# A change to a kernel

A Trainium2 kernel in raw Bass. Each change is traced through the code before it is run; then its result is given, and at the end why.

## The inputs

The reference program's inputs, by name, type and shape:

~~~text
L0_attn_a_x: float32 [2, 1024, 128]
L0_attn_a_time_maa_x: float32 [1, 1, 128]
L0_attn_a_time_maa_w: float32 [1, 1, 128]
L0_attn_a_time_maa_k: float32 [1, 1, 128]
L0_attn_a_time_maa_v: float32 [1, 1, 128]
L0_attn_a_time_maa_r: float32 [1, 1, 128]
L0_attn_a_maa_w1: float32 [128, 128]
L0_attn_a_maa_w2: float32 [4, 32, 128]
L0_attn_a_decay_w1: float32 [128, 64]
L0_attn_a_decay_w2: float32 [64, 128]
L0_attn_a_time_decay: float32 [1, 1, 128]
L0_attn_a_time_faaaa: float32 [1, 16, 1, 1, 8]
L0_attn_a_Wr: float32 [128, 128]
L0_attn_a_Wk: float32 [128, 128]
L0_attn_a_Wv: float32 [128, 128]
L0_attn_a_Wo: float32 [128, 128]
L0_attn_a_ln_g: float32 [128]
L0_attn_a_ln_b: float32 [128]
L0_attn_b_w_qkv: float32 [3072, 128]
L0_attn_b_w_out: float32 [128, 1024]
L0_attn_b_b_out: float32 [128]
L0_ffn_gate_w: float32 [128, 32]
L0_ffn_shared_gate_w: float32 [128, 256]
L0_ffn_shared_up_w: float32 [128, 256]
L0_ffn_shared_down_w: float32 [256, 128]
L0_ffn_routed_gate_w: float32 [32, 128, 256]
L0_ffn_routed_up_w: float32 [32, 128, 256]
L0_ffn_routed_down_w: float32 [32, 256, 128]
~~~

## The kernel

This version passes the check below. Parts that the changes do not touch are left out, as marked.

~~~python
from contextlib import ExitStack
import concourse.bass as bass
from concourse import mybir
F32 = mybir.dt.float32
BF16 = mybir.dt.bfloat16
I32 = mybir.dt.int32
U32 = mybir.dt.uint32
ALU = mybir.AluOpType
ACT = mybir.ActivationFunctionType
AX = mybir.AxisListType.X
P = 128
C = 128
BATCH = 2
SEQ = 1024
TOK = BATCH * SEQ
TILES = TOK // P
CHUNK = 512
CT = CHUNK // P
STEPS = TOK // CHUNK
HALVES = SEQ // CHUNK
EPS = 1e-5
ARENA = 23808
BACK_AT = ARENA - TOK
CREDIT = 1
# ... lines 25 to 29 left out
D_B = 64
PAIRS = HEADS_B * D_B // P
LEVELS = 5
QK = 3 * CHUNK
TILES_B = QK // P
# ... lines 35 to 42 stand in the diff
               ("tile_reset", EXPERTS * TILES), ("slot_no", SLOTS), ("tile_start", TILES),
               ("mask_causal", 32), ("mask_block", 32), ("half", TILES), ("pick", N_A * P)]:
    CONST[_n] = (_at, _w)
    _at += _w
CONST_COLS = _at
class Chain:
    def __init__(self, eng, sem):
        self.eng, self.sem, self.n, self.moving = eng, sem, 0, 0
    def __call__(self, ins):
        ins.then_inc(self.sem, 1)
        self.n += 1
        self.eng.wait_ge(self.sem, self.moving + self.n)
    def enter(self, i, per):
        self.moving, self.start, self.per = i * per, self.n, per
    def leave(self, times):
        assert self.n - self.start == self.per, (self.n - self.start, self.per)
        self.moving, self.n = 0, self.start + self.per * times
def hybrid_block(nc, w, out):
    with ExitStack() as ctx:
        def sb(name, shape, dt=F32):
            return ctx.enter_context(nc.sbuf_tensor(name, shape, dt))
        def sem(name):
            return ctx.enter_context(nc.semaphore(name))
        psum = ctx.enter_context(nc.psum_tensor("psum", [P, 8 * 512], F32))
        bank = [psum[:, i * 512:i * 512 + 512] for i in range(8)]
        experts = sb("experts", [P, EXPERTS * WROW])
        x_tok = sb("x_tok", [P, TOK])
        const = sb("const", [P, CONST["pick"][0]])
        vectors = sb("vectors", [P, 9])
        gate_w = sb("gate_w", [P, EXPERTS])
# ... lines 73 to 78 stand in the diff
        mask_bf, pair_bf = attend_bf[:, 0:P], attend_bf[:, P:2 * P]
        masks = sem("masks")
        stat = sb("stat", [P, 4 * CT])
        arena = sb("arena", [P, ARENA])
        used = [0]
        def carve(n):
            at = used[0]
            used[0] += n
            assert used[0] <= ARENA, used[0]
            return arena[:, at:at + n]
        def constant(name):
            at, width = CONST[name]
# ... lines 91 to 100 stand in the diff
        def tiles_of(ap):
            return ap.rearrange("p (a b) -> p a b", b=C)
        def over(col):
            return col.unsqueeze(2).to_broadcast([P, CT, C])
        mean, var, rstd = (stat[:, CT * i:CT * i + CT] for i in range(3))
        def norm_first(dve, chain, src, centred, square):
# ... lines 107 to 110 left out
            dve.tensor_scalar(var, var, 1.0 / C, EPS, ALU.mult, ALU.add).then_inc(ln_var, 1)
        def norm_last(dve, centred, target, n):
            dve.wait_ge(ln_rstd, n + 1)
            return dve.tensor_tensor(tiles_of(target), tiles_of(centred), over(rstd), ALU.mult)
        def norm(dve, chain, src, centred, square, target, n, free):
# ... lines 116 to 122 stand in the diff
        w2 = carve(C)
        dw1 = carve(DECAY)
        dw2 = carve(C)
        dw2_mean = carve(C)
# ... lines 127 to 142 left out
        s = {n: sem("a_" + n) for n in (
# ... lines 144 to 146 left out
        credited = [s[n] for n in "diag kv xf tf o y_done yn_t yn_copied rkv g diag_in state xs d added".split()]
        def a_pe(pe):
# ... lines 149 to 176 left out
            def project(g, half, n):
# ... lines 178 to 182 left out
                at = (1, 2, 0)[n]
# ... lines 184 to 263 left out
        def a_act(act):
# ... lines 265 to 269 left out
            def copy_x(g, half):
                act.wait_ge(s["xt"], g + 1)
                act.wait_ge(s["xf"], 4 * (g - half) + CREDIT)
                if half:
                    act.wait_ge(s["xs"], g + CREDIT)
                    act.activation(a_x[1][:, 0:1], a_x[0][:, CHUNK:CHUNK + 1], ACT.Copy)
                act.activation(a_x[half][:, 1:CHUNK + 1], XT_BANK[:, :], ACT.Copy).then_inc(s["xs"], 1)
# ... lines 277 to 291 left out
            def copy_y(g, half):
                act.wait_ge(s["yn_t"], g + 1 + CREDIT)
                act.wait_ge(s["o"], g + CREDIT)
                act.activation(a_ynt, XT_BANK[:, :], ACT.Identity, scale=ln_g, bias=ln_b)\
                   .then_inc(s["yn_copied"], 1)
# ... lines 297 to 310 left out
        def a_pool(pool):
# ... lines 312 to 315 left out
            def recurrence(g, half, m):
# ... lines 317 to 320 left out
                pool.tensor_tensor(a_g[m % 2], a_r[half], a_state[:, m, 0:CHUNK], ALU.mult).then_inc(s["g"], 1)
                if m == 3:
                    pool.wait_ge(s["diag"], g + 1 + CREDIT)
                    pool.tensor_tensor(a_diag, a_diag, a_v[half], ALU.mult).then_inc(s["dv"], 1)
            with pool.Fori(0, BATCH) as b:
# ... lines 326 to 334 left out
                for m in range(N_A):
                    recurrence(g1, 1, m)
                    if m == 2:
                        norm_power(pool, 2 * g + 2)
                norm_power(pool, 2 * g + 3)
# ... lines 340 to 345 stand in the diff
            chain(dve.tensor_scalar(dw2[0:DECAY, :].rearrange("p (h n) -> p h n", n=N_A),
                                    dw2_mean[0:DECAY, 0:HEADS_A].unsqueeze(2).to_broadcast([DECAY, HEADS_A, N_A]),
                                    1.0 / N_A, None, ALU.mult))
            chain(dve.tensor_copy(dw2_mean[0:DECAY, :], dw2[0:DECAY, :]))
# ... lines 350 to 355 left out
            i.then_inc(s["weights"], 1)
            dve.wait_ge(loaded_x, 16)
            def norm_x(g, half):
                def free():
                    if half == 0:
                        dve.wait_ge(s["yn_t"], g + CREDIT)
                    else:
                        dve.wait_ge(s["xt"], g)
                norm(dve, chain, tiles_of(x_tok[:, bass.ds(g * CHUNK, CHUNK)]), a_norm[0], a_norm[1], a_norm[2],
                     2 * (g - half) + half, free).then_inc(s["xn"], 1)
            def shift(g, half):
                dve.wait_ge(s["xs"], g + 1 + CREDIT)
# ... lines 368 to 413 left out
            def add_output(g, half):
                dve.wait_ge(s["o"], g + 1 + CREDIT)
                chunk = x_tok[:, bass.ds(g * CHUNK, CHUNK)]
# ... lines 417 to 443 left out
                norm_y_first(g1, 1)
                norm_y_last(g1, 1)
                add_output(g1, 1)
            chain.leave(BATCH)
# ... lines 448 to 747 stand in the diff
        b_q, b_k = carve(QK), carve(QK)
        b_v = [carve(TILES_B * P).rearrange("p (i d) -> p i d", d=P) for _ in range(2)]
        b_s = carve(QK)
        b_max = carve(2 * TILES_B)
        b_e = [carve(QK) for _ in range(2)]
# ... lines 753 to 759 left out
        b_pool, at = [b_x], 0
        scratch = b_v[0].rearrange("p i d -> p (i d)"), b_v[1].rearrange("p i d -> p (i d)")
        for level in range(1, LEVELS + 1):
            width = TOK // 2 ** level
            b_pool.append(scratch[0][:, 0:width] if level == 1 else scratch[1][:, at:at + width])
            at += 0 if level == 1 else width
        h = {n: sem("b_" + n) for n in (
            "xn xt x pooled packed ready proj drained scored subbed turned expd summed y_out z_out divided normed o "
            "acc").split()}
# ... lines 769 to 777 stand in the diff
                filled += [("in", n + 1, j) for j in range(9)]
            if n >= 1:
                filled += [("out", n - 1, j) for j in range(2)]
# ... lines 781 to 783 left out
        S, Y, Z = bank[2:4], bank[4:6], bank[6:8]
# ... lines 785 to 796 left out
        def packed(level, side, dst):
# ... lines 798 to 803 left out
            if level < 4:
                pairs = half.rearrange("p b r (g two k) -> p b r g two k", two=2, k=16)
                to = dst[:, :, level, :, 0:64] if level == 2 else dst[:, :, 3, :, 0:32]
                to = to.rearrange("p b r (g k) -> p b r g k", k=16)
# ... lines 808 to 811 left out
        def places(r, i):
            if i < 8:
                return [(slice(0, 64), lambda a: a[:, 64 * i:64 * i + 64])]
            if i < 11:
                span, first = (2, 4 * (i - 8)) if i < 10 else (4, 0)
# ... lines 817 to 825 left out
        def b_pe(pe):
            with pe.Fori(0, STEPS) as c:
                pe.wait_ge(h["xn"], c + 1)
                pe.wait_ge(h["x"], c + CREDIT)
                for i in range(CT):
                    mm = pe.transpose(bank[0][:, i * P:i * P + P], b_norm[2][:, i * C:i * C + C], ident)
# ... lines 832 to 836 left out
            def bank_free(kind, n, j):
                before = turn_of[kind, n, j] - 2
                if before >= 0:
                    kind, n, j = filled[before]
# ... lines 841 to 974 left out
            def copy_y(n):
                act.wait_ge(h["summed"], 2 * n + 2)
                after(act, h["normed"], n)
                act.activation(b_y, psum[:, 4 * 512:6 * 512], ACT.Copy).then_inc(h["y_out"], 1)
# ... lines 979 to 995 left out
        def b_dve(dve, chain):
# ... lines 997 to 1002 left out
            for c in range(STEPS):
                dve.wait_ge(h["x"], c + 1 + CREDIT)
                two = half_columns(b_x, c).rearrange("p i (n two) -> p i n two", two=2)
                to = b_pool[1][:, c * CHUNK // 2:(c + 1) * CHUNK // 2].rearrange("p (i n) -> p i n", i=8)
# ... lines 1007 to 1013 left out
            x3 = x_tok[:, :].rearrange("p (i c) -> p i c", c=C)
            chain(dve.tensor_tensor(x3, x3, b_bias.unsqueeze(1).to_broadcast([P, TILES, C]), ALU.add))
            def soften(n, part):
                rough = part == ROUGH
                count = part.stop - part.start
                s4 = chunk_of(b_s, part)
                top = (b_max[:, 0:16] if part == FINE else b_max[:, 16:24]).rearrange("p (h i) -> p h i", h=2)
                src = scores_of[:, :, 0:count, :]
# ... lines 1022 to 1029 left out
            def divide(n):
# ... lines 1031 to 1036 left out
                dve.transpose(b_rec, b_rz.unsqueeze(2).to_broadcast([P, SEQ // 32, 32])).then_inc(h["divided"], 1)
                dve.wait_ge(h["divided"], n + 1)
            def gather_out(n):
                for j in range(2):
                    dve.wait_ge(h["o"], 2 * n + j + 1)
                    at = n // PAIRS * SEQ + j * CHUNK
# ... lines 1043 to 1045 left out
            for n in range(0, UNITS + 1):
# ... lines 1047 to 1050 left out
                if n < UNITS:
                    soften(n, ROUGH)
                if n >= 1:
# ... lines 1054 to 1063 stand in the diff
                pool.wait_ge(h["pooled"], STEPS + level - 1)
                for to, part in packed(level, 0, b_even):
                    i = pool.tensor_copy(to, part)
            i.then_inc(h["packed"], 1)
            for n in range(UNITS):
# ... lines 1069 to 1071 left out
                pool.tensor_tensor(b_yn, b_y, b_rec, ALU.mult).then_inc(h["normed"], 1)
        def b_sp(sp):
# ... lines 1074 to 1076 left out
            def out_weights_in(n):
                sp.dma_start(b_wo[n % 2], w["w_out"][n % PAIRS]).then_inc(wo_in[n % 2], 16)
            sp.wait_ge(h["xn"], 1)
            sp.dma_start(b_bias, w["b_out"].to_broadcast([P, C])).then_inc(bias_in, 16)
# ... lines 1081 to 1083 left out
            for n in range(2, UNITS):
                sp.wait_ge(h["proj"], 9 * (n - 2) + 9)
# ... lines 1086 to 1088 left out
        final = sem("final")
# ... lines 1090 to 1093 left out
        later = [(pick, w["constants"][:, CONST["pick"][0]:CONST_COLS]), (gate_w[:, :], w["gate_w"]),
# ... lines 1095 to 1097 left out
        EXPERT_LOADS = 8
        @block.sync
        def _(sp):
            for c in credited:
                sp.sem_inc(c, CREDIT)
            sp.dma_start(tiles_of(x_tok[:, :]), w["x"].rearrange("i p c -> p i c")).then_inc(loaded_x, 16)
            for dst, src in loads:
                sp.dma_start(dst, src).then_inc(loaded, 16)
            for dst, src in later:
                sp.dma_start(dst, src).then_inc(loaded_later, 16)
            for i in range(EXPERT_LOADS):
# ... lines 1109 to 1116 stand in the diff
            for c in range(STEPS):
                sp.wait_ge(final, c + 1)
                sp.dma_start(out[c * CT:c * CT + CT].rearrange("i p c -> p i c"),
                             tiles_of(x_tok[:, c * CHUNK:c * CHUNK + CHUNK])).then_inc(stored, 16)
            sp.wait_ge(stored, 16 * STEPS)
        @block.tensor
        def _(pe):
# ... lines 1124 to 1128 left out
        def _(act):
            act.wait_ge(loaded, LOADS * 16)
            act.wait_ge(masks, 1)
            for n, name in enumerate(("mask_causal", "mask_block")):
                for j in range(4):
                    rows, at = slice(32 * j, 32 * j + 32), 64 * n + j % 2 * 32
# ... lines 1135 to 1145 left out
        def _(pool):
            pool.memset(zeros[:, :], 0.0).then_inc(zero_row, 1)
            pool.memset(ones_bf, 1.0)
            pool.wait_ge(loaded, LOADS * 16)
            pool.tensor_copy(later_bf, constant("later")).then_inc(zero_row, 1)
            pool.memset(mask_bf, -1e30).then_inc(masks, 1)
            a_pool(pool)
# ... lines 1153 to 1160 stand in the diff
            f_dve(dve, chain, 0)
            b_dve(dve, chain)
            f_dve(dve, chain, 1)
            for c in range(STEPS):
                add_experts(dve, 1, c).then_inc(final, 1)
def _constants():
    import numpy as np
    c = np.zeros((P, CONST_COLS), np.float32)
    def put(name, value):
        at, width = CONST[name]
# ... lines 1171 to 1182 left out
    put("tile_start", (P * np.arange(float(TILES)))[None])
# ... lines 1184 to 1188 left out
def kernel(**inputs):
# ... lines 1190 to 1194 left out
    col = lambda v: np.ascontiguousarray(v.reshape(C, 1))
# ... lines 1196 to 1227 left out
~~~

## The check

Each version is built for the chip and then run in the instruction-level simulator with its race detector on. The run must end, and the outputs must be finite and agree with the reference within bounds. A version can fail by a data race, a semaphore race, a deadlock, NaN or inf, wrong values, a read of memory that it has not written, or a refusal by the build. The simulator fills memory that was never written with NaN and refuses most reads of bytes that still belong to an earlier tile.

## Change 1, to the kernel above

~~~diff
--- before.py
+++ after.py
@@ -35,8 +35,12 @@
 EXPERTS = 32
 INNER = 256
 WROW = 2 * INNER + INNER // P * C
-SLOTS = 48
-assert SLOTS >= TOK // P + EXPERTS - 1 and SLOTS % 4 == 0
+SLOT_ROWS = 64
+SLOTS = 64
+RUNS = SLOTS * SLOT_ROWS // P
+ROW = C + 1
+ROUNDER = 2.0 ** 23
+assert SLOTS >= TOK // SLOT_ROWS + EXPERTS - 1 and RUNS % 4 == 0
 CONST = {}
 _at = 0
 for _n, _w in [("ident", P), ("head_ones", P), ("later", P), ("expert_rank", EXPERTS),
@@ -73,6 +77,8 @@
         shared_up = sb("shared_up", [P, 2 * INNER])
         shared_down = sb("shared_down", [P, INNER // P * C])
         zeros = sb("zeros", [P, C])
+        place_col = sb("place_col", [P, 1])
+        spare = sb("spare", [P, RUNS])
         exact_bf = sb("exact_bf", [P, 2 * P], BF16)
         ones_bf, later_bf = exact_bf[:, 0:P], exact_bf[:, P:2 * P]
         attend_bf = sb("attend_bf", [P, 2 * P], BF16)
@@ -91,10 +97,11 @@
             return const[:, at:at + width]
         ident = constant("ident")
         (maa_x, maa_w, maa_k, maa_v, maa_r, t_decay, faaaa, ln_g, ln_b) = (vectors[:, i:i + 1] for i in range(9))
-        sorted_x = nc.dram_tensor("sorted_x", (SLOTS * P, C), F32, kind="Internal").ap()
-        sorted_y = nc.dram_tensor("sorted_y", (SLOTS * P, C), F32, kind="Internal").ap()
+        sorted_x = [nc.dram_tensor(f"sorted_x{k}", (RUNS * P, ROW), F32, kind="Internal").ap() for k in range(2)]
+        y_tok = nc.dram_tensor("y_tok", (TOK + RUNS * P, C), F32, kind="Internal").ap()
         loaded, loaded_later = sem("loaded"), sem("loaded_later")
         loaded_x, loaded_experts = sem("loaded_x"), sem("loaded_experts")
+        ids = sem("ids")
         zero_row, zeroed, stored = sem("zero_row"), sem("zeroed"), sem("stored")
         dve_chain, act_chain, pool_chain = sem("dve_chain"), sem("act_chain"), sem("pool_chain")
         ln_var, ln_rstd = sem("ln_var"), sem("ln_rstd")
@@ -116,7 +123,7 @@
             norm_first(dve, chain, src, centred, square)
             free()
             return norm_last(dve, centred, target, n)
-        def norm_power(pool, n):
+        def norm_power(pool, n, var=var, rstd=rstd):
             pool.wait_ge(ln_var, n + 1)
             pool.tensor_tensor(rstd, var, constant("half")[:, 0:CT], ALU.pow).then_inc(ln_rstd, 1)
         w1 = carve(4 * MIX)
@@ -340,6 +347,11 @@
         def a_dve(dve):
             chain = Chain(dve, dve_chain)
             dve.wait_ge(loaded, LOADS * 16)
+            dve.reduce_sum(place_col[:, 0:1], constant("later"), AX).then_inc(ids, 1)
+            dve.wait_ge(ids, 1)
+            chain(dve.tensor_scalar(place_col[:, 0:1], place_col[:, 0:1], -1.0, -1.0, ALU.mult, ALU.add))
+            chain(dve.tensor_scalar(spare[:, :], constant("slot_no")[:, 0:RUNS], float(P), float(TOK), ALU.mult, ALU.add))
+            dve.tensor_scalar(spare[:, :], spare[:, :], place_col[:, 0:1], None, ALU.add).then_inc(ids, 1)
             chain(dve.memset(a_x[0][:, 0:1], 0.0))
             chain(dve.reduce_sum(dw2_mean[0:DECAY, 0:HEADS_A],
                                  dw2[0:DECAY, :].rearrange("p (h n) -> p h n", n=N_A), AX))
@@ -448,300 +460,302 @@
             dve.wait_ge(s["added"], TOK // CHUNK + CREDIT)
             return chain
         used[0] = 0
-        f_norm = [carve(CHUNK) for _ in range(3)]
-        f_xt = carve(CHUNK)
-        f_xt_all = carve(TOK)
+        f_xs = carve(TILES * ROW).rearrange("p (i c) -> p i c", c=ROW)
+        f_square = carve(CHUNK)
+        f_xt = carve(TOK)
         f_gated = [carve(CHUNK) for _ in range(2)]
         f_h = [carve(CHUNK) for _ in range(2)]
-        f_xs = carve(TOK)
         f_one_hot = sb("one_hot", [P, EXPERTS * TILES], BF16)
+        f_mean, f_var, f_rstd = (carve(TILES) for _ in range(3))
         f_best = carve(TILES)
         f_score = carve(TILES)
         f_pick = [carve(CT * EXPERTS) for _ in range(2)]
-        f_upto, f_ends, f_place = (carve(EXPERTS * TILES) for _ in range(3))
+        f_rank = carve(CT)
+        f_upto, f_place = (carve(EXPERTS * TILES) for _ in range(2))
         f_tiles, f_first, f_upto_slot, f_ones = (carve(EXPERTS) for _ in range(4))
         f_slot_cmp = carve(SLOTS * EXPERTS)
         f_slot_row, f_place_row = carve(SLOTS), carve(TILES)
         f_slot_at, f_row = sb("slot_at", [P, SLOTS], I32), sb("row", [P, TILES], U32)
-        f_gx = [carve(C) for _ in range(4)]
+        f_to = sb("to", [P, RUNS], U32)
+        f_gx = [carve(ROW) for _ in range(4)]
         f_gxt = [carve(P) for _ in range(2)]
         f_sg = [carve(INNER) for _ in range(2)]
         f_sh = [carve(INNER) for _ in range(2)]
         f_sht = [carve(INNER) for _ in range(2)]
         f_gy = [carve(C) for _ in range(4)]
+        f_w = [carve(WROW) for _ in range(4)]
         assert used[0] <= BACK_AT, used[0]
         f_back = arena[:, BACK_AT:ARENA]
         LN_F, LN_B = [2 * STEPS, 4 * STEPS], 3 * STEPS
-        t = {n: sem("f_" + n) for n in (
-            "xn xt xt_copied xs logits shared gated h down best scored rank counts placed rows "
-            "scaled gx_t gxt gu sg sh sh_t sht y y_copied").split()}
+        def after(eng, signal, count):
+            if count > 0:
+                eng.wait_ge(signal, count)
+        signals = ("ids xn xt xt_copied logits best scored scaled counts rank placed rows shared gated h y_shared down "
+                   "gx_t gxt gu sg sh sh_t sht y y_copied to").split()
+        ts = [{n: sem(f"f{k}_{n}") for n in signals} for k in range(2)]
         gathered = [sem(f"f_gathered{c}") for c in range(STEPS)]
-        scattered, slot_in = sem("f_scattered"), [sem(f"f_slot_in{j}") for j in range(4)]
-        slot_out = [sem(f"f_slot_out{j}") for j in range(4)]
-        credited += [t[n] for n in "down y xt xt_copied xs gated h scored gx_t gxt gu sg sh sh_t sht y_copied".split()]
-        credited += slot_out
-        def chunks(eng, stages, last=None, chain=None, per=0):
-            first = -min(d for _, d in stages + [(None, 0)])
-            end = STEPS - 1 - (last is not None)
-            def step(c, stages):
-                for stage, d in stages:
-                    if not isinstance(c, int) or c + d >= 0:
-                        stage(c + d)
-            for c in range(-1, first):
-                step(c, stages)
-            with eng.Fori(first, end) as c:
-                if chain:
-                    chain.enter(c - first, per)
-                step(c, stages)
-            if chain:
-                chain.leave(end - first)
-            if last:
-                step(end, last)
+        scattered, returned = sem("f_scattered"), [sem(f"f_returned{j}") for j in range(4)]
+        slot_in, w_slot = [sem(f"f_slot_in{j}") for j in range(4)], [sem(f"f_w_slot{j}") for j in range(4)]
         def f_pe(pe, k):
-            def turn(c):
-                g = c + STEPS * k
-                pe.wait_ge(t["xn"], g + 1)
-                pe.wait_ge(t["xt_copied"], g + CREDIT)
+            t = ts[k]
+            for c in range(STEPS):
+                pe.wait_ge(t["xn"], c + 1)
+                after(pe, t["xt_copied"], c)
                 for i in range(CT):
-                    mm = pe.transpose(bank[0][:, i * P:i * P + P], f_norm[2][:, i * C:i * C + C], ident)
+                    mm = pe.transpose(bank[0][:, i * P:i * P + P], f_xs[:, c * CT + i, 0:C], ident)
                 mm.then_inc(t["xt"], 1)
-            def logits(c):
-                g = c + STEPS * k
-                pe.wait_ge(t["xt_copied"], g + 1 + CREDIT)
-                if not isinstance(g, int) or c > 0:
-                    pe.wait_ge(t["best"], g)
+                pe.wait_ge(t["xt_copied"], c + 1)
+                after(pe, t["best"], c)
                 for i in range(CT):
-                    mm = pe.matmul(bank[1][:, i * EXPERTS:i * EXPERTS + EXPERTS], f_xt[:, i * P:i * P + P], gate_w[:, :],
-                                   start=True, stop=True)
+                    mm = pe.matmul(bank[1][:, i * EXPERTS:i * EXPERTS + EXPERTS],
+                                   f_xt[:, c * CHUNK + i * P:c * CHUNK + i * P + P], gate_w[:, :], start=True, stop=True)
                 mm.then_inc(t["logits"], 1)
+            pe.wait_ge(t["best"], STEPS)
+            pe.wait_ge(zero_row, 2)
+            pe.matmul(bank[1][:, :], ones_bf, f_one_hot[:, :], start=True, stop=True).then_inc(t["counts"], 1)
+            pe.matmul(bank[0][:, :], later_bf, f_one_hot[:, :], start=True, stop=True).then_inc(t["rank"], 1)
             def shared_in(c):
-                g = c + STEPS * k
-                pe.wait_ge(t["h"], 2 * g + CREDIT)
+                after(pe, t["h"], 2 * c)
                 for n in (0, 2, 1, 3):
-                    pe.matmul(bank[2 + n][:, :], shared_up[:, n * P:n * P + P], f_xt_all[:, bass.ds(c * CHUNK, CHUNK)],
+                    pe.matmul(bank[2 + n][:, :], shared_up[:, n * P:n * P + P], f_xt[:, c * CHUNK:c * CHUNK + CHUNK],
                               start=True, stop=True).then_inc(t["shared"], 1)
             def shared_out(c):
-                g = c + STEPS * k
-                pe.wait_ge(t["h"], 2 * g + 2 + CREDIT)
-                pe.wait_ge(t["down"], g + CREDIT)
+                pe.wait_ge(t["h"], 2 * c + 2)
+                after(pe, t["down"], c)
                 for i in range(CT):
                     for half in range(2):
                         mm = pe.matmul(bank[6][:, i * C:i * C + C], f_h[half][:, i * P:i * P + P],
                                        shared_down[:, half * C:half * C + C], start=(half == 0), stop=(half == 1))
-                mm.then_inc(t["y"], 1)
-            chunks(pe, [(shared_in, 0), (turn, 1), (logits, 1), (shared_out, 0)],
-                   last=[(shared_in, 0), (turn, 1), (logits, 1)])
-            pe.wait_ge(t["best"], STEPS * (k + 1))
-            pe.wait_ge(zero_row, 2)
-            pe.matmul(bank[1][:, :], ones_bf, f_one_hot[:, :], start=True, stop=True).then_inc(t["counts"], 1)
-            pe.matmul(bank[0][:, :], later_bf, f_one_hot[:, :], start=True, stop=True).then_inc(t["rank"], 1)
-            shared_out(STEPS - 2)
-            shared_in(STEPS - 1)
-            shared_out(STEPS - 1)
-            pe.wait_ge(t["rows"], k + 1)
-            pe.wait_ge(t["down"], STEPS * (k + 1) + CREDIT)
+                mm.then_inc(t["y_shared"], 1)
+            for c in range(STEPS):
+                shared_in(c)
+                shared_out(c)
+            pe.wait_ge(t["placed"], 1)
+            pe.wait_ge(t["down"], STEPS)
+            pe.wait_ge(t["rows"], 1)
+            pe.wait_ge(loaded_experts, 16 * EXPERT_LOADS)
             expert_at = {}
-            def find(stage):
-                def load(s, j):
-                    expert_at[stage] = pe.value_load(f_slot_at[0:1, bass.ds(s, 1)], min_val=0,
-                                                     max_val=(EXPERTS - 1) * WROW)
-                return load
-            def turn_in(s, j):
-                n = SLOTS * k + s
-                pe.wait_ge(slot_in[j], 16 * (SLOTS // 4 * k + 1) + 4 * (s - j))
-                pe.wait_ge(t["gxt"], n - 1 + CREDIT)
-                pe.transpose(bank[j % 2][:, 0:P], f_gx[j], ident).then_inc(t["gx_t"], 1)
-            def gate_up(s, j):
-                n = SLOTS * k + s
-                w_up = experts[:, bass.ds(expert_at["up"], 2 * INNER)]
-                pe.wait_ge(t["gxt"], n + 1 + CREDIT)
-                pe.wait_ge(t["sh"], n - 1 + CREDIT)
-                pe.matmul(bank[2 + j % 2][:, :], f_gxt[j % 2], w_up, start=True, stop=True)\
-                  .then_inc(t["gu"], 1)
-            def turn_h(s, j):
-                n = SLOTS * k + s
-                pe.wait_ge(t["sh"], n + 1 + CREDIT)
-                pe.wait_ge(t["sht"], n - 1 + CREDIT)
+            def find(s):
+                expert_at[s] = pe.value_load(f_slot_at[0:1, 2 * s:2 * s + 1], min_val=0, max_val=(EXPERTS - 1) * WROW)
+            def turn_in(s):
+                pe.wait_ge(slot_in[s % 4], 16 * (RUNS // 4 * k + s // 4 + 1))
+                after(pe, t["gxt"], s - 1)
+                pe.transpose(bank[s % 2][:, 0:P], f_gx[s % 4][:, 0:C], ident).then_inc(t["gx_t"], 1)
+            def gate_up(s):
+                pe.wait_ge(t["gxt"], s + 1)
+                after(pe, t["sh"], s - 1)
+                pe.matmul(bank[2 + s % 2][0:64, :], f_gxt[s % 2][:, 0:64], experts[:, bass.ds(expert_at[s], 2 * INNER)],
+                          start=True, stop=True)
+                pe.wait_ge(w_slot[s % 4], 16 * (RUNS // 4 * k + s // 4 + 1))
+                pe.matmul(bank[2 + s % 2][64:P, :], f_gxt[s % 2][:, 64:P], f_w[s % 4][:, 0:2 * INNER],
+                          start=True, stop=True).then_inc(t["gu"], 1)
+            def turn_h(s):
+                pe.wait_ge(t["sh"], s + 1)
+                after(pe, t["sht"], s - 1)
                 for half in range(2):
                     part = slice(half * P, half * P + P)
-                    mm = pe.transpose(bank[4 + j % 2][:, part], f_sh[j % 2][:, part], ident)
+                    mm = pe.transpose(bank[4 + s % 2][:, part], f_sh[s % 2][:, part], ident)
                 mm.then_inc(t["sh_t"], 1)
-            def down(s, j):
-                n = SLOTS * k + s
-                w_down = experts[:, bass.ds(expert_at["down"] + 2 * INNER, 2 * C)]
-                pe.wait_ge(t["sht"], n + 1 + CREDIT)
-                pe.wait_ge(t["y_copied"], n - 1 + CREDIT)
+            def down(s):
+                pe.wait_ge(t["sht"], s + 1)
+                after(pe, t["y_copied"], s - 1)
+                w_down = experts[:, bass.ds(expert_at[s] + 2 * INNER, 2 * C)]
                 for half in range(2):
-                    mm = pe.matmul(bank[6 + j % 2][:, 0:C], f_sht[j % 2][:, half * P:half * P + P],
-                                   w_down[:, half * C:half * C + C], start=(half == 0), stop=(half == 1))
+                    pe.matmul(bank[6 + s % 2][0:64, 0:C], f_sht[s % 2][:, half * P:half * P + 64],
+                              w_down[:, half * C:half * C + C], start=(half == 0), stop=(half == 1))
+                    mm = pe.matmul(bank[6 + s % 2][64:P, 0:C], f_sht[s % 2][:, half * P + 64:half * P + P],
+                                   f_w[s % 4][:, 2 * INNER + half * C:2 * INNER + half * C + C],
+                                   start=(half == 0), stop=(half == 1))
                 mm.then_inc(t["y"], 1)
-            pe.wait_ge(loaded_experts, 16 * EXPERT_LOADS)
-            slots(pe, [(find("up"), 0), (find("down"), -2), (turn_in, 1), (gate_up, 0), (down, -2), (turn_h, -1)])
-        def slots(eng, stages):
-            lead = max(d for _, d in stages)
-            lag = min(d for _, d in stages)
-            first, last = 4, SLOTS - 4
-            def step(s, j):
-                for stage, d in stages:
-                    if isinstance(s, int) and not 0 <= s + d < SLOTS:
-                        continue
-                    stage(s + d, (j + d) % 4)
-            for s in range(-lead, first):
-                step(s, s % 4)
-            with eng.Fori(first // 4, last // 4) as i:
-                for j in range(4):
-                    step(i * 4 + j, j)
-            for s in range(last, SLOTS - lag):
-                step(s, s % 4)
+            for s in range(-1, RUNS + 2):
+                if 0 <= s < RUNS:
+                    find(s)
+                if s + 1 < RUNS:
+                    turn_in(s + 1)
+                if 0 <= s < RUNS:
+                    gate_up(s)
+                if 0 <= s - 2:
+                    down(s - 2)
+                if 0 <= s - 1 < RUNS:
+                    turn_h(s - 1)
         def f_act(act, k):
-            def copy_x(c):
-                g = c + STEPS * k
-                act.wait_ge(t["xt"], g + 1 + CREDIT)
-                if not isinstance(g, int) or g > 0:
-                    act.wait_ge(t["logits"], g)
-                act.activation(f_xt, bank[0][:, :], ACT.Copy)
-                act.activation(f_xt_all[:, bass.ds(c * CHUNK, CHUNK)], bank[0][:, :], ACT.Copy).then_inc(t["xt_copied"], 1)
-            def gate_shared(c):
-                g = c + STEPS * k
+            t = ts[k]
+            for c in range(STEPS):
+                act.wait_ge(t["xt"], c + 1)
+                act.activation(f_xt[:, c * CHUNK:c * CHUNK + CHUNK], bank[0][:, :], ACT.Copy).then_inc(t["xt_copied"], 1)
+            act.wait_ge(t["best"], STEPS)
+            act.activation(f_score, f_best, ACT.Sigmoid).then_inc(t["scored"], 1)
+            for c in range(STEPS):
                 for n in range(2):
-                    act.wait_ge(t["shared"], 4 * g + 2 * n + 1)
-                    act.wait_ge(t["h"], 2 * g + CREDIT)
+                    act.wait_ge(t["shared"], 4 * c + 2 * n + 1)
+                    after(act, t["h"], 2 * (c - 1) + n + 1)
                     act.activation(f_gated[n], bank[2 + n][:, :], ACT.Silu).then_inc(t["gated"], 1)
-            chunks(act, [(gate_shared, 0), (copy_x, 1)])
-            act.wait_ge(t["best"], STEPS * (k + 1))
-            act.activation(f_score, f_best, ACT.Sigmoid).then_inc(t["scored"], 1)
-            gate_shared(STEPS - 1)
-            def copy_in(s, j):
-                n = SLOTS * k + s
-                act.wait_ge(t["gx_t"], n + 1 + CREDIT)
-                act.wait_ge(t["gu"], n - 1 + CREDIT)
-                act.activation(f_gxt[j % 2], bank[j % 2][:, 0:P], ACT.Copy).then_inc(t["gxt"], 1)
-            def gate(s, j):
-                n = SLOTS * k + s
-                act.wait_ge(t["gu"], n + 1 + CREDIT)
-                act.wait_ge(t["sh"], n - 1 + CREDIT)
-                act.activation(f_sg[j % 2], bank[2 + j % 2][:, 0:INNER], ACT.Silu).then_inc(t["sg"], 1)
-            def copy_y(s, j):
-                n = SLOTS * k + s
-                act.wait_ge(t["y"], STEPS * (k + 1) + n + 1 + CREDIT)
-                act.wait_ge(slot_out[j], 16 * (SLOTS // 4) * k + 4 * (s - j) + CREDIT)
-                act.activation(f_gy[j], bank[6 + j % 2][:, 0:C], ACT.Copy).then_inc(t["y_copied"], 1)
-            slots(act, [(copy_in, 1), (gate, 0), (copy_y, -2)])
+            def copy_in(s):
+                act.wait_ge(t["gx_t"], s + 1)
+                after(act, t["gu"], s - 1)
+                act.activation(f_gxt[s % 2], bank[s % 2][:, 0:P], ACT.Copy).then_inc(t["gxt"], 1)
+            def gate(s):
+                act.wait_ge(t["gu"], s + 1)
+                after(act, t["sh"], s - 1)
+                act.activation(f_sg[s % 2], bank[2 + s % 2][:, 0:INNER], ACT.Silu).then_inc(t["sg"], 1)
+            def copy_y(s):
+                act.wait_ge(t["y"], s + 1)
+                after(act, returned[s % 4], 16 * (RUNS // 4 * k + s // 4))
+                act.activation(f_gy[s % 4], bank[6 + s % 2][:, 0:C], ACT.Copy).then_inc(t["y_copied"], 1)
+            for s in range(-1, RUNS + 2):
+                if s + 1 < RUNS:
+                    copy_in(s + 1)
+                if 0 <= s < RUNS:
+                    gate(s)
+                if 0 <= s - 2:
+                    copy_y(s - 2)
+        def part_of(col, c, width=CT):
+            return col[:, c * width:c * width + width]
         def f_dve(dve, chain, k):
-            def norm_chunk(c):
-                g = c + STEPS * k
-                def free():
-                    dve.wait_ge(t["xt"], g + CREDIT)
-                    dve.wait_ge(t["xs"], g + CREDIT)
-                chunk = x_tok[:, bass.ds(c * CHUNK, CHUNK)]
-                norm(dve, chain, tiles_of(chunk), f_norm[0], f_norm[1], f_norm[2], c + LN_F[k], free).then_inc(t["xn"], 1)
+            t = ts[k]
+            dve.tensor_scalar(f_xs[:, :, C], constant("tile_start"), place_col[:, 0:1], None, ALU.add).then_inc(t["ids"], 1)
+            chain(dve.memset(f_ones, 1.0))
+            def over_tiles(col, c):
+                return part_of(col, c).unsqueeze(2).to_broadcast([P, CT, C])
+            def norm_start(c):
+                src = tiles_of(x_tok[:, c * CHUNK:c * CHUNK + CHUNK])
+                to = f_xs[:, c * CT:c * CT + CT, 0:C]
+                chain(dve.reduce_sum(part_of(f_mean, c), src, AX))
+                chain(dve.scalar_tensor_tensor(to, over_tiles(f_mean, c), -1.0 / C, src, ALU.mult, ALU.add))
+                chain(dve.tensor_tensor(tiles_of(f_square), to, to, ALU.mult))
+                chain(dve.reduce_sum(part_of(f_var, c), tiles_of(f_square), AX))
+                dve.tensor_scalar(part_of(f_var, c), part_of(f_var, c), 1.0 / C, EPS, ALU.mult, ALU.add).then_inc(ln_var, 1)
+            def norm_end(c):
+                to = f_xs[:, c * CT:c * CT + CT, 0:C]
+                dve.wait_ge(ln_rstd, LN_F[k] + c + 1)
+                dve.tensor_tensor(to, to, over_tiles(f_rstd, c), ALU.mult).then_inc(t["xn"], 1)
             def route(c):
-                g = c + STEPS * k
-                dve.wait_ge(t["logits"], g + 1)
+                dve.wait_ge(t["logits"], c + 1)
                 logit = bank[1][:, 0:CT * EXPERTS].rearrange("p (i e) -> p i e", e=EXPERTS)
-                best = f_best[:, bass.ds(c * CT, CT)]
-                chain(dve.reduce_max(best, logit, AX))
+                best = part_of(f_best, c)
                 wide = lambda a: a.unsqueeze(2).to_broadcast([P, CT, EXPERTS])
                 is_best, key = (a.rearrange("p (i e) -> p i e", e=EXPERTS) for a in f_pick)
                 falling = constant("expert_rank").unsqueeze(1).to_broadcast([P, CT, EXPERTS])
+                chain(dve.reduce_max(best, logit, AX))
                 chain(dve.tensor_tensor(is_best, logit, wide(best), ALU.is_ge))
                 chain(dve.tensor_tensor(key, is_best, falling, ALU.mult))
-                chain(dve.reduce_max(stat[:, 3 * CT:4 * CT], key, AX))
+                chain(dve.reduce_max(f_rank, key, AX))
                 dve.tensor_tensor(
-                    f_one_hot[:, :].rearrange("p (e i) -> p i e", e=EXPERTS)[:, bass.ds(c * CT, CT), :],
-                    falling, wide(stat[:, 3 * CT:4 * CT]), ALU.is_equal).then_inc(t["best"], 1)
-                dve.wait_ge(t["best"], g + 1)
-            def product_shared(c):
-                g = c + STEPS * k
-                dve.wait_ge(t["y"], g + SLOTS * k + CREDIT)
-                for n in range(2):
-                    dve.wait_ge(t["shared"], 4 * g + 2 * n + 2)
-                    dve.wait_ge(t["gated"], 2 * g + n + 1 + CREDIT)
-                    dve.tensor_tensor(f_h[n], f_gated[n], bank[4 + n][:, :], ALU.mult).then_inc(t["h"], 1)
-            def add_shared(c):
-                g = c + STEPS * k
-                chunk = x_tok[:, bass.ds(c * CHUNK, CHUNK)]
-                dve.wait_ge(t["y"], g + SLOTS * k + 1 + CREDIT)
-                dve.tensor_tensor(chunk, chunk, bank[6][:, :], ALU.add).then_inc(t["down"], 1)
-            chunks(dve, [(norm_chunk, 1), (add_shared, -1), (product_shared, 0), (route, 1)], chain=chain, per=8)
+                    f_one_hot[:, :].rearrange("p (e i) -> p i e", e=EXPERTS)[:, c * CT:c * CT + CT, :],
+                    falling, wide(f_rank), ALU.is_equal).then_inc(t["best"], 1)
+                dve.wait_ge(t["best"], c + 1)
+            for c in range(STEPS + 1):
+                if c < STEPS:
+                    norm_start(c)
+                if c >= 1:
+                    norm_end(c - 1)
+                if c >= 2:
+                    route(c - 2)
+            route(STEPS - 1)
             by = lambda a: a.rearrange("p (e i) -> p e i", e=EXPERTS)
             spread = lambda a: a.unsqueeze(2).to_broadcast([P, EXPERTS, TILES])
-            chain(dve.memset(f_ones, 1.0))
-            dve.wait_ge(t["counts"], k + 1)
+            dve.wait_ge(t["counts"], 1)
             chain(dve.tensor_tensor_scan(f_upto, constant("tile_reset"), bank[1][:, :], 0.0, ALU.mult, ALU.add))
-            starts = constant("tile_start").unsqueeze(1).to_broadcast([P, EXPERTS, TILES])
-            chain(dve.tensor_tensor(by(f_ends), spread(by(f_upto)[:, :, TILES - 1]), starts, ALU.is_gt))
-            chain(dve.reduce_sum(f_tiles, by(f_ends), AX))
+            chain(dve.tensor_scalar(f_tiles, by(f_upto)[:, :, TILES - 1], SLOT_ROWS / 2 - 0.5, 1.0 / SLOT_ROWS,
+                                    ALU.add, ALU.mult))
+            chain(dve.tensor_scalar(f_tiles, f_tiles, ROUNDER, None, ALU.add))
+            chain(dve.tensor_scalar(f_tiles, f_tiles, ROUNDER, None, ALU.subtract))
             chain(dve.tensor_tensor_scan(f_upto_slot, f_ones, f_tiles, 0.0, ALU.mult, ALU.add))
             chain(dve.tensor_tensor(f_first, f_upto_slot, f_tiles, ALU.subtract))
-            chain(dve.tensor_scalar(f_first, f_first, float(P), None, ALU.mult))
-            dve.wait_ge(t["rank"], k + 1)
+            chain(dve.tensor_scalar(f_first, f_first, float(SLOT_ROWS), None, ALU.mult))
+            dve.wait_ge(t["rank"], 1)
             chain(dve.tensor_tensor(f_place, f_upto, bank[0][:, :], ALU.add))
             chain(dve.tensor_tensor(by(f_place), by(f_place), spread(f_first), ALU.add))
             chain(dve.tensor_tensor(f_place, f_place, f_one_hot[:, :], ALU.mult))
             chain(dve.reduce_sum(f_place_row, f_place.rearrange("p (e i) -> p i e", e=EXPERTS), AX))
             dve.tensor_copy(f_row[:, :], f_place_row).then_inc(t["placed"], 1)
+            def product_shared(c):
+                after(dve, t["y_shared"], c)
+                for n in range(2):
+                    dve.wait_ge(t["shared"], 4 * c + 2 * n + 2)
+                    dve.wait_ge(t["gated"], 2 * c + n + 1)
+                    dve.tensor_tensor(f_h[n], f_gated[n], bank[4 + n][:, :], ALU.mult).then_inc(t["h"], 1)
+            def add_shared(c):
+                chunk = x_tok[:, c * CHUNK:c * CHUNK + CHUNK]
+                dve.wait_ge(t["y_shared"], c + 1)
+                dve.tensor_tensor(chunk, chunk, bank[6][:, :], ALU.add).then_inc(t["down"], 1)
+            product_shared(0)
             by_slot = f_slot_cmp.rearrange("p (s e) -> p s e", e=EXPERTS)
             chain(dve.tensor_tensor(by_slot, f_upto_slot.unsqueeze(1).to_broadcast([P, SLOTS, EXPERTS]),
                                     constant("slot_no").unsqueeze(2).to_broadcast([P, SLOTS, EXPERTS]), ALU.is_le))
             chain(dve.reduce_sum(f_slot_row, by_slot, AX))
             chain(dve.tensor_scalar(f_slot_row, f_slot_row, EXPERTS - 1.0, float(WROW), ALU.min, ALU.mult))
             dve.tensor_copy(f_slot_at[:, :], f_slot_row).then_inc(t["rows"], 1)
-            add_shared(STEPS - 2)
-            product_shared(STEPS - 1)
-            add_shared(STEPS - 1)
-            def product(s, j):
-                n = SLOTS * k + s
-                dve.wait_ge(t["sg"], n + 1 + CREDIT)
-                dve.wait_ge(t["sh_t"], n - 1 + CREDIT)
-                dve.tensor_tensor(f_sh[j % 2], f_sg[j % 2], bank[2 + j % 2][:, INNER:2 * INNER], ALU.mult)\
+            for c in range(STEPS):
+                add_shared(c)
+                if c + 1 < STEPS:
+                    product_shared(c + 1)
+            def product(s):
+                dve.wait_ge(t["sg"], s + 1)
+                after(dve, t["sh_t"], s - 1)
+                dve.tensor_tensor(f_sh[s % 2], f_sg[s % 2], bank[2 + s % 2][:, INNER:2 * INNER], ALU.mult)\
                    .then_inc(t["sh"], 1)
-            def copy_h(s, j):
-                n = SLOTS * k + s
-                dve.wait_ge(t["sh_t"], n + 1 + CREDIT)
-                dve.wait_ge(t["y"], STEPS * (k + 1) + n - 1 + CREDIT)
-                dve.tensor_copy(f_sht[j % 2], bank[4 + j % 2][:, 0:INNER]).then_inc(t["sht"], 1)
-            slots(dve, [(copy_h, -1), (product, 0)])
-            dve.wait_ge(t["down"], STEPS * (k + 1) + CREDIT)
+            def copy_h(s):
+                dve.wait_ge(t["sh_t"], s + 1)
+                after(dve, t["y"], s - 1)
+                dve.tensor_copy(f_sht[s % 2], bank[4 + s % 2][:, 0:INNER]).then_inc(t["sht"], 1)
+            for s in range(0, RUNS + 1):
+                if s >= 1:
+                    copy_h(s - 1)
+                if s < RUNS:
+                    product(s)
+            dve.wait_ge(t["down"], STEPS)
         def add_experts(dve, k, c):
-            dve.wait_ge(gathered[c], 16 * CT * (k + 1))
+            dve.wait_ge(gathered[c], 16 * (k + 1))
             part = slice(c * CHUNK, c * CHUNK + CHUNK)
             return dve.tensor_tensor(x_tok[:, part], x_tok[:, part], f_back[:, part], ALU.add)
         def f_pool(pool, k):
-            def power(c):
-                norm_power(pool, c + LN_F[k])
-            def keep_x(c):
-                pool.wait_ge(t["xn"], c + STEPS * k + 1)
-                pool.tensor_copy(f_xs[:, bass.ds(c * CHUNK, CHUNK)], f_norm[2]).then_inc(t["xs"], 1)
-            chunks(pool, [(power, 1), (keep_x, 1)])
-            x3 = f_xs.rearrange("p (i c) -> p i c", c=C)
-            pool.wait_ge(t["xs"], STEPS * (k + 1) + CREDIT)
-            pool.wait_ge(t["scored"], k + 1 + CREDIT)
-            pool.tensor_tensor(x3, x3, f_score.unsqueeze(2).to_broadcast([P, TILES, C]), ALU.mult).then_inc(t["scaled"], 1)
-            pool.wait_ge(t["scaled"], k + 1)
-            pool.wait_ge(t["placed"], k + 1)
-            pool.wait_ge(zeroed, 16)
+            t = ts[k]
+            for c in range(STEPS):
+                norm_power(pool, c + LN_F[k], part_of(f_var, c), part_of(f_rstd, c))
+            pool.wait_ge(t["xt"], STEPS)
+            pool.wait_ge(t["scored"], 1)
+            rows = f_xs[:, :, 0:C]
+            pool.tensor_tensor(rows, rows, f_score.unsqueeze(2).to_broadcast([P, TILES, C]), ALU.mult)\
+                .then_inc(t["scaled"], 1)
+            pool.wait_ge(t["scaled"], 1)
+            pool.wait_ge(t["ids"], 1)
+            pool.wait_ge(t["placed"], 1)
+            pool.wait_ge(zeroed, 64)
             for i in range(TILES):
-                pool.indirect_dma_start(out=sorted_x, out_offset=bass.IndirectOffsetOnAxis(ap=f_row[:, i:i + 1], axis=0),
-                                        in_=f_xs[:, i * C:i * C + C], in_offset=None).then_inc(scattered, 16)
+                pool.indirect_dma_start(out=sorted_x[k], out_offset=bass.IndirectOffsetOnAxis(ap=f_row[:, i:i + 1], axis=0),
+                                        in_=f_xs[:, i, :], in_offset=None).then_inc(scattered, 16)
+            for s in range(RUNS):
+                pool.wait_ge(slot_in[s % 4], 16 * (RUNS // 4 * k + s // 4 + 1))
+                pool.tensor_copy(f_to[:, s:s + 1], f_gx[s % 4][:, C:ROW]).then_inc(t["to"], 1)
+                pool.wait_ge(t["to"], s + 1)
+                pool.wait_ge(t["y_copied"], s + 1)
+                pool.indirect_dma_start(out=y_tok, out_offset=bass.IndirectOffsetOnAxis(ap=f_to[:, s:s + 1], axis=0),
+                                        in_=f_gy[s % 4], in_offset=None).then_inc(returned[s % 4], 16)
+        def f_sp(sp, k):
+            t = ts[k]
+            def weights(s):
+                after(sp, t["y"], s - 3)
+                at = sp.value_load(f_slot_at[0:1, 2 * s + 1:2 * s + 2], min_val=0, max_val=(EXPERTS - 1) * WROW)
+                sp.dma_start(f_w[s % 4], w["experts"][:, bass.ds(at, WROW)]).then_inc(w_slot[s % 4], 16)
+            def fetch(s):
+                after(sp, t["gx_t"], s - 3)
+                after(sp, t["to"], s - 3)
+                sp.dma_start(f_gx[s % 4], sorted_x[k][s * P:s * P + P, :]).then_inc(slot_in[s % 4], 16)
+            sp.wait_ge(t["rows"], 1)
+            for s in range(4):
+                weights(s)
+            sp.wait_ge(scattered, 16 * TILES * (k + 1))
+            for s in range(4):
+                fetch(s)
+            for s in range(4, RUNS):
+                fetch(s)
+                weights(s)
             for j in range(4):
-                pool.wait_ge(slot_out[j], 16 * (SLOTS // 4) * (k + 1) + CREDIT)
-        def gather(pool, c):
-            for i in range(c * CT, c * CT + CT):
-                pool.indirect_dma_start(out=f_back[:, i * C:i * C + C], out_offset=None, in_=sorted_y,
-                                        in_offset=bass.IndirectOffsetOnAxis(ap=f_row[:, i:i + 1], axis=0))\
-                    .then_inc(gathered[c], 16)
-        def f_sp(sp, k):
-            sp.wait_ge(scattered, 16 * TILES * (k + 1))
-            def fetch(s, j):
-                n = SLOTS * k + s
-                if not isinstance(n, int) or n >= 4:
-                    sp.wait_ge(t["gx_t"], n - 3 + CREDIT)
-                sp.dma_start(f_gx[j], sorted_x[bass.ds(s * P, P), :]).then_inc(slot_in[j], 16)
-            def store(s, j):
-                sp.wait_ge(t["y_copied"], SLOTS * k + s + 1 + CREDIT)
-                sp.dma_start(sorted_y[bass.ds(s * P, P), :], f_gy[j]).then_inc(slot_out[j], 16)
-            slots(sp, [(fetch, 3), (store, -3)])
+                sp.wait_ge(returned[j], 16 * (RUNS // 4) * (k + 1))
+            for c in range(STEPS):
+                sp.dma_start(tiles_of(f_back[:, c * CHUNK:c * CHUNK + CHUNK]),
+                             y_tok[c * CHUNK:c * CHUNK + CHUNK].rearrange("(i p) c -> p i c", p=P)).then_inc(gathered[c], 16)
         used[0] = 0
         b_x = carve(TOK)
         b_odd, b_even = carve(TOK // 2), carve(TOK // 2)
@@ -769,9 +783,6 @@
         w_in, wo_in, bias_in = [sem(f"b_w_in{r}") for r in range(2)], [sem(f"b_wo_in{r}") for r in range(2)], sem("b_bias_in")
         credited += [h[n] for n in "xt x".split()]
         UNITS = BATCH * PAIRS
-        def after(eng, signal, count):
-            if count > 0:
-                eng.wait_ge(signal, count)
         filled = []
         for n in range(-1, UNITS + 1):
             if n + 1 < UNITS:
@@ -1054,10 +1065,7 @@
                     gather_out(n - 1)
             dve.wait_ge(h["acc"], 2 * UNITS)
         def b_pool_engine(pool):
-            gather(pool, 0)
             for c in range(STEPS):
-                if c + 1 < STEPS:
-                    gather(pool, c + 1)
                 norm_power(pool, c + LN_B)
             pool.memset(b_ones, 1.0).then_inc(h["ready"], 1)
             for level in range(1, LEVELS + 1):
@@ -1109,8 +1117,12 @@
                 part = slice(i * EXPERTS * WROW // EXPERT_LOADS, (i + 1) * EXPERTS * WROW // EXPERT_LOADS)
                 sp.dma_start(experts[:, part], w["experts"][:, part]).then_inc(loaded_experts, 16)
             sp.wait_ge(zero_row, 1)
-            sp.dma_start(sorted_x.rearrange("(s p) c -> p s c", p=P), zeros[:, :].unsqueeze(1).to_broadcast([P, SLOTS, C]))\
-              .then_inc(zeroed, 16)
+            sp.wait_ge(ids, 2)
+            for k in range(2):
+                empty = sorted_x[k].rearrange("(s p) c -> p s c", p=P)
+                sp.dma_start(empty[:, :, 0:C], zeros[:, :].unsqueeze(1).to_broadcast([P, RUNS, C])).then_inc(zeroed, 16)
+                sp.wait_ge(zeroed, 32 * k + 16)
+                sp.dma_start(empty[:, :, C], spare[:, :], allow_slow_non_contiguous=True).then_inc(zeroed, 16)
             f_sp(sp, 0)
             b_sp(sp)
             f_sp(sp, 1)
@@ -1153,8 +1165,6 @@
             f_pool(pool, 0)
             b_pool_engine(pool)
             f_pool(pool, 1)
-            for c in range(STEPS):
-                gather(pool, c)
         @block.vector
         def _(dve):
             chain = a_dve(dve)
~~~

### Trace

1. Hunks, in order.
 - Constants: SLOT_ROWS 64, SLOTS 64, RUNS 32, ROW 129, ROUNDER; `slot_no` widens to 64.
 - New `place_col`, `spare`.
 - Two `sorted_x` of 4096 x 129; `y_tok` of 6144 x 128; semaphore `ids`.
 - `norm_power` takes var and rstd.
 - `a_dve` computes `place_col` and `spare`.
 - Phase F is unrolled: `ts[k]` replaces `t`, credits go, `f_xs` is [P,16,129]; `f_w`, `f_to`, `returned`, `w_slot` are new.
 - `after` moves up; the pool gathers become SP loads.
 - SP fills both `sorted_x`; the pool's tail gather goes.

2. Space. Arena: f_xs 2064, square 512 (2576), xt 2048 (4624), gated and h 2048 (6672), mean/var/rstd 48, best and score 32 (6752), pick 256, rank 4 (7012), upto and place 1024, four of 32 (8164), slot_cmp 2048 (10212), rows 80, gx 516, gxt 256, sg/sh/sht 1536 (12600), gy 512, f_w 3072, so 16184. `assert used[0] <= BACK_AT` compares with 21760 and holds.
SBUF in bytes: arena 95232, experts 98304, x_tok 8192, const 1088*4 = 4352, vectors 36, gate_w 128, shared 3072, zeros 512, place_col 4, spare 128, exact and attend 1024, stat 64, one_hot 1024, slot_at 256, row 64, to 128. The sum is 212520. The Trainium skill's SBUF page leaves about 208 KiB, or 212992. It fits by a few hundred bytes; rounding vectors and place_col up to 32-byte multiples costs 56. Allocations in left-out lines are unseen, so this stays a small risk.

3. Ids. `f_place = f_upto + bank[0]` only yields a zero-based place if `later` holds -1 for k >= p, so its row sum is -(p+1); `-1.0, -1.0, mult, add` gives p. The `put` line is left out, but the passing placement requires that sign. `spare` is 128*r + 2048 + p, at most 6143, inside 6144 rows. The first reduce increments `ids` to 1 and DVE waits; the next two writes are chained; the last raises it to 2, which SP awaits. SP holds there only after the earlier loads were issued, so DVE's `loaded` wait can pass.

4. Fill of `sorted_x`. For k=0 SP waits 16 with one DMA out. For k=1 it waits 48: the three issued DMAs total exactly 48, so no partial count can meet it. The pool waits 64, all four. Columns 0:C and C are disjoint bytes.

5. Norm and route. `norm_start` chains every dependent pair and increments `ln_var`; the pool indices are 8..11 and 16..19, with B at 12..15. DVE order: start0; start1,end0; start2,end1,route0; start3,end2,route1; end3,route2; route3. PE at c=1 needs xn 2 (end1), then best 1 (route0), both reachable. At c=3 it needs xn 4 and best 3, again in order. Bank 0 is rewritten after `xt_copied` c, bank 1 after `best`. Counts wait for best 4; rank in bank 0 follows PE's own wait on xt_copied 4.

6. Does the pool scale `f_xs` while PE still reads it? `pool.wait_ge(t["xt"], STEPS)` closes that. The id column is covered by the wait on `ids`, and the scatter by `scaled` and `placed`.

7. Slot arithmetic. (count+31.5)/64: 0 gives 0.492, 1 gives 0.508, 64 gives 1.492, 65 gives 1.508; adding 2^23 in one stored fp32 operation and subtracting in the next gives 0, 1, 1, 2. At most 63 slots are used of 64, so rows stay below 4096 and each token's place is unique.

8. Shared expert. PE order 0,2,1,3 makes count 4c+1 bank 2, 4c+2 bank 4, 4c+3 bank 3, 4c+4 bank 5; ACT and DVE waits match. `f_gated[n]` waits for h 2(c-1)+n+1, `f_h` for y_shared c, bank 6 for down c. `product_shared(0)` sits before the slot table; PE's shared_in(0) needs nothing from that table, so no cycle arises.

9. Expert pipeline, PSUM. turn_in(s) waits gxt s-1, that is copy_in(s-2), same bank. gate_up(s) waits sh s-1, turn_h sht s-1, down y_copied s-1: each names the reader of s-2. Entry is held by placed 1 (banks 0 and 1 read) and down 4 (bank 6, and 2 to 5 through h).

10. Half-bank matmuls: can the second `start` in `down` clear the first group's bits? The outputs are partitions 0:64 and 64:P. The PSUM page of the Trainium skill says a first matmul clears bank x quadrants written, and groups in different quadrants are independent. So half 1 accumulates correctly in both. Start partition 64 with M=64 is a lawful column tile.

11. SP and pool progress. weights(0..3) and fetch(0..3) need no slot progress. fetch(4) needs gx_t 1 and to 1; weights(4) needs y 1, given by PE step 2, which uses only runs 0..3. fetch(s) sits behind weights(s-1), wanting y s-4, finished by PE step s-3; turn_in(s) comes at step s-1. `to` s-3 needs pool copy s-4, behind y_copied s-4, also early enough. Last trip: fetch(31) needs gx_t 28, and copy_y(31) needs returned[3] = 112 at k=0, given by run 27. No cycle.

12. Buffer reuse. `f_gx[j]` is refilled after both gx_t and to. `f_w[j]` is refilled after y s-3, i.e. down(s-4). `f_gy[j]` waits `returned`. Each of the four-way semaphores has one DMA in flight: fetch(s+4) follows a wait that follows slot_in(s), and scatter s+4 follows ACT's wait on returned. The DMA page's warning about two DMAs sharing a count therefore does not bite.

13. Scatter back. `f_to` is copied after the pool's own slot_in wait, then `to` and y_copied are awaited. Targets are either token ids or that row's spare id, all unique; the DMA page demands unique indices. All 2048 token rows of `y_tok` are written before SP's waits of 16*8*(k+1), so the load into `f_back` reads no unwritten row. `(i p) c` matches id = 128i + p.

14. Phase edges. `add_experts` now waits 16*(k+1), one DMA per chunk. b_sp starts after all `returned`, later than the removed order. b_pool_engine writes `b_ones` after ln_var of B, which seems to hang on the gathered chunks; the b_dve lines are left out. At k=1 DVE writes the id column and `f_ones` (8132, inside b_v[0]) at once; b_dve ended on `acc` 2*UNITS, past the last PE use of b_v through normed and o. `y_tok` at k=1 is written after SP's next fetches, hence after the earlier loads.

15. Registers: PE keeps 32 loaded offsets in `expert_at`, each used within two further steps. The Trainium skill does not say how many a builder allows. Phase F's semaphores grow by 33 to 71 here, and `ids` is one more.

16. Weighing: no wait or index was found wrong. The riskiest new access is `f_w[s % 4]` being refilled under down(s-4), closed by `after(sp, t["y"], s - 3)`. What remains is the narrow SBUF margin and the unrolled registers. The forecast is a pass.

Verdict before the run: it passes the check (chance of passing: 77 in 100).

### Result

The version passed the check. It also gave the right result on a Trainium2 chip.

## Why change 1 passed

A near version failed with a data race:

~~~text
RaceCondition: Single-core race (core 0)
WRITE(y_tok) without proper synchronization with prior op WRITE(y_tok) that updates f_returned0 to 16, but this WRITE only waited on f_returned0 >= 0. Both are SDMA packets (numbered per (queue, engine) ring, over the whole run, in the order their producers registered them): prior is packet #16 on SWDGE queue 0 (qPoolDynamic) engine 5; current is packet #17 on SWDGE queue 0 (qPoolDynamic) engine 5: same ring (engine 5), but no packet from #16 up to (not including) #17 carries DMB or WB, and a bit on the later packet itself orders nothing before it. Remedy: DMB or WB on the earlier packet (or o [cut]
[cut]
~~~

From that version to this one (the hunks that bear on the fault; one other is left out):

~~~diff
--- before.py
+++ after.py
@@ -77,6 +77,7 @@
         shared_up = sb("shared_up", [P, 2 * INNER])
         shared_down = sb("shared_down", [P, INNER // P * C])
-        zeros = sb("zeros", [P, ROW])
+        zeros = sb("zeros", [P, C])
         place_col = sb("place_col", [P, 1])
+        spare = sb("spare", [P, RUNS])
         exact_bf = sb("exact_bf", [P, 2 * P], BF16)
         ones_bf, later_bf = exact_bf[:, 0:P], exact_bf[:, P:2 * P]
@@ -98,5 +99,5 @@
         (maa_x, maa_w, maa_k, maa_v, maa_r, t_decay, faaaa, ln_g, ln_b) = (vectors[:, i:i + 1] for i in range(9))
         sorted_x = [nc.dram_tensor(f"sorted_x{k}", (RUNS * P, ROW), F32, kind="Internal").ap() for k in range(2)]
-        y_tok = nc.dram_tensor("y_tok", (TOK + P, C), F32, kind="Internal").ap()
+        y_tok = nc.dram_tensor("y_tok", (TOK + RUNS * P, C), F32, kind="Internal").ap()
         loaded, loaded_later = sem("loaded"), sem("loaded_later")
         loaded_x, loaded_experts = sem("loaded_x"), sem("loaded_experts")
@@ -347,9 +348,9 @@
             chain = Chain(dve, dve_chain)
             dve.wait_ge(loaded, LOADS * 16)
-            dve.wait_ge(zero_row, 1)
             dve.reduce_sum(place_col[:, 0:1], constant("later"), AX).then_inc(ids, 1)
             dve.wait_ge(ids, 1)
             chain(dve.tensor_scalar(place_col[:, 0:1], place_col[:, 0:1], -1.0, -1.0, ALU.mult, ALU.add))
-            dve.tensor_scalar(zeros[:, C:ROW], place_col[:, 0:1], float(TOK), None, ALU.add).then_inc(ids, 1)
+            chain(dve.tensor_scalar(spare[:, :], constant("slot_no")[:, 0:RUNS], float(P), float(TOK), ALU.mult, ALU.add))
+            dve.tensor_scalar(spare[:, :], spare[:, :], place_col[:, 0:1], None, ALU.add).then_inc(ids, 1)
             chain(dve.memset(a_x[0][:, 0:1], 0.0))
             chain(dve.reduce_sum(dw2_mean[0:DECAY, 0:HEADS_A],
@@ -1119,6 +1120,8 @@
             sp.wait_ge(ids, 2)
             for k in range(2):
-                sp.dma_start(sorted_x[k].rearrange("(s p) c -> p s c", p=P),
-                             zeros[:, :].unsqueeze(1).to_broadcast([P, RUNS, ROW])).then_inc(zeroed, 16)
+                empty = sorted_x[k].rearrange("(s p) c -> p s c", p=P)
+                sp.dma_start(empty[:, :, 0:C], zeros[:, :].unsqueeze(1).to_broadcast([P, RUNS, C])).then_inc(zeroed, 16)
+                sp.wait_ge(zeroed, 32 * k + 16)
+                sp.dma_start(empty[:, :, C], spare[:, :], allow_slow_non_contiguous=True).then_inc(zeroed, 16)
             f_sp(sp, 0)
             b_sp(sp)
~~~

The easiest place to break is the scatter `out=y_tok`, whose offsets come from the id column. Successive scatters s and s+1 are not ordered by `returned`; only s+4 is, through `copy_y`. So safety rests on every row of the 32 runs having its own target.

Tokens have unique ids. The other 2048 of 4096 rows are padding and keep the fill. Here the fill is `spare`: 128*r + 2048 + p, from 2048 to 6143, and `y_tok` has `TOK + RUNS * P` = 6144 rows. No two rows in one pass over the runs share a target.

The near version filled the column from `zeros[:, C:ROW]`, TOK + p, the same for every run, with `TOK + P` rows. Padding in different runs at the same p then hit one row. The message shows it: a write to `y_tok` raised `f_returned0` to 16 (run 0), and a later packet on the same ring "only waited on f_returned0 >= 0". The later one is likely another early run's scatter; the message does not name it. The rule comes from the message, and a skill page agrees: packets of one ring are not ordered as writes. Those rows are never loaded back, so harm to the near version's output on a chip is doubtful; not run.

The trace in hindsight. The forecast was right. Step 13 decided it: "Targets are either token ids or that row's spare id, all unique", resting on step 3's 128*r + 2048 + p, at most 6143.

Step 14's "written after SP's next fetches, hence after the earlier loads" needs more than issue order: issue order alone does not complete those loads. They are complete once `add_experts` passes `gathered[c]` at 16, before DVE can raise `placed` at k=1; that k=0 call lies in left-out `b_dve` lines, as does step 14's reading of `b_ones`.

The other steps' numbers recount correctly. Step 3's sign of `later` rested on an unseen `put`. Step 16 ranked `f_w` as riskiest, though the near version broke at step 13's scatter. The pass settles the doubts over SBUF margin and registers.

To carry over. When padding rows are scattered along with real rows by several indirect DMAs in flight, check that the padding targets are unique across all those DMAs, not just within one, or that a completion wait separates them.
